# A change to a kernel

A Trainium2 kernel in Tile. Each change is traced through the code before it is run; then its result is given, and at the end why.

## The inputs

From the reference program:

~~~python
kernel_name = 'mk_prb_d1_jaxref_r4_bec8d0'
~~~

The reference program's inputs, by name, type and shape:

~~~text
L0_attn_x: float32 [4, 2048, 256]
L0_attn_Wq: float32 [256, 1024]
L0_attn_Wk: float32 [256, 1024]
L0_attn_Wv: float32 [256, 512]
L0_attn_Wo: float32 [512, 256]
L0_attn_Wg: float32 [256, 8]
L0_attn_bg: float32 [8]
L0_attn_Wog: float32 [256, 512]
L0_ffn_gate_w: float32 [64, 256]
L0_ffn_gate_bias: float32 [64]
L0_ffn_w_gate: float32 [64, 256, 128]
L0_ffn_w_up: float32 [64, 256, 128]
L0_ffn_w_down: float32 [64, 128, 256]
~~~

## The kernel

This version passes the check below. Parts that the changes do not touch are left out, as marked.

~~~python
from contextlib import ExitStack
import concourse.bass as bass
import concourse.tile as tile
from concourse import mybir
from concourse.masks import make_identity
from concourse._compat import with_exitstack
F32 = mybir.dt.float32
F32R = mybir.dt.float32r
F16 = mybir.dt.float16
BF16 = mybir.dt.bfloat16
I32 = mybir.dt.int32
AF = mybir.ActivationFunctionType
ALU = mybir.AluOpType
AX = mybir.AxisListType
PSUM = bass.MemoryType.PSUM
DRAM = bass.MemoryType.DRAM
P = 128
NT = 8192
NTL = NT // 128
D = 256
SEQ = 2048
H, DK, DV = 8, 128, 64
E, CAP, I = 64, 256, 128
G, TG, K = 8, 4, 8
SCALE = 2.5
GATE_NORM = 16.0
EPS = 1e-5
RT = 4
RB = RT * P
NB = NT // RB
S = 256
NS = NT // S
NCK = S // P
XW = D + E
ROWS = NT + P
UMIN = -40.0
# ... lines 37 to 51 stand in the diff
AHEAD = 2
EXPERTS = 4.7
def bc(ap, axis, n):
    a = ap.unsqueeze(axis)
    shape = list(a.shape)
    shape[axis] = n
    return a.to_broadcast(shape)
@with_exitstack
def gla_moe_kernel(ctx: ExitStack, tc: tile.TileContext, x, Wq, Wk, Wv, Wo, Wg, bg, Wog,
                   gate_wT, gate_bias, w_gate, w_up, w_down, out):
    nc = tc.nc
    xf = x.flatten_outer_dims()
    of = out.flatten_outer_dims()
    const = ctx.enter_context(tc.tile_pool(name="const", bufs=1))
    wts = ctx.enter_context(tc.tile_pool(name="wts", bufs=1))
    dram = ctx.enter_context(tc.tile_pool(name="dram", bufs=1, space=DRAM))
# ... lines 68 to 79 stand in the diff
    tmpc = setup.enter_context(tc.tile_pool(name="tmpc", bufs=1))
    ones = tmpc.tile([P, P], F32, name="ones")
    nc.vector.memset(ones, 1.0)
    u_le = const.tile([P, P], F32, name="u_le")
    nc.gpsimd.affine_select(out=u_le, in_=ones, pattern=[[1, P]], compare_op=ALU.is_ge,
                            fill=0.0, base=0, channel_multiplier=-1)
# ... lines 86 to 114 stand in the diff
    sq = const.tile([P, 6], F32, name="sq")
    nc.vector.memset(sq, 0.0)
    fit = const.tile([P, 6], F32, name="fit")
    unfit = const.tile([P, 6], F32, name="unfit")
    undo = const.tile([P, 1], F32, name="undo")
    def squares(j, t):
        n = t.shape[1] * t.shape[2]
        junk = stg1.tile([P, n], BF16, tag="junk", name="junk")
        nc.scalar.activation(junk, t.rearrange("p c n -> p (c n)"), AF.Square, accum_out=sq[:, j:j + 1])
    def fit_scales(js, tot):
        n = js.stop - js.start
        n2 = stg1.tile([P, n], F32, tag="n2", name="n2")
        nc.vector.tensor_reduce(n2, tot, axis=AX.X, op=ALU.add)
        y = stg1.tile([P, n], I32, tag="y", name="y")
        nc.vector.tensor_scalar(y, n2.bitcast(I32), 24, None, ALU.logical_shift_right)
        nc.vector.tensor_scalar(fit[:, js].bitcast(I32), y, -2.0 ** 23, 204 * 2.0 ** 23, ALU.mult, ALU.add)
        nc.vector.tensor_scalar(unfit[:, js].bitcast(I32), y, 2.0 ** 23, 40 * 2.0 ** 23, ALU.mult, ALU.add)
    def fit_small(j0, j1):
        js = slice(j0, j1)
        tot = ps["pj"].tile([P, j1 - j0], F32, tag="pj", name="tot")
        for k, u in enumerate((u_le, u_gt)):
# ... lines 136 to 138 left out
    def load_weight(name, j, w, n, pause=False):
        parts = []
        for i, c in enumerate(range(0, n, 512)):
            staged[0] += 1
            pool, tag = ((qk, "k"), (qk, "qt"), (ktp, "kt"))[staged[0] % 3]
            t = pool.tile([P, 2, 512], F32, tag=tag, name=f"{name}_f{i}")
            parts.append((slice(c, c + 512), t))
            def load(t=t, c=c):
                nc.sync.dma_start(out=t, in_=w.rearrange("(c p) n -> p c n", p=P)[:, :, c:c + 512])
            if not (pause and c):
                load()
        hl = tuple(wts.tile([P, 2, n], F16, name=f"{name}_{k}") for k in "hl")
        raw[name] = (j, parts) + hl
        return load
    def fit_weight(name):
# ... lines 154 to 160 stand in the diff
                                               stop=(i + c == len(parts))).ins
        fit_scales(slice(j, j + 1), tot)
    def split(hi, lo, t, scale):
        return (nc.scalar.activation(hi, t, AF.Copy, scale=scale).ins,
                nc.vector.scalar_tensor_tensor(lo, in0=t, scalar=scale, in1=hi,
                                               op0=ALU.mult, op1=ALU.subtract).ins)
    def split_weight(name, half=None):
        j, parts, hi, lo = raw[name]
        for i, (cs_, t) in enumerate(parts):
            if half in (None, i):
                made["hi " + name], made["lo " + name] = split(hi[:, :, cs_], lo[:, :, cs_], t, fit[:, j:j + 1])
        if half != 1:
            wparts[name] = (hi, lo)
    def split_wo(t):
        nc.vector.tensor_tensor(undo, unfit[:, WQ:WQ + 1], unfit[:, WK:WK + 1], ALU.mult)
        nc.vector.tensor_tensor(undo, undo, unfit[:, WV:WV + 1], ALU.mult)
        nc.vector.tensor_scalar(undo, undo, 0.5 / (QFIT * KFIT * VFIT), None, ALU.mult)
        hi = wts.tile([P, 4, D], F32R, name="wo_h")
        lo = wts.tile([P, 4, D], F32R, name="wo_l")
        split(hi, lo, t, undo)
        wparts["wo"] = (hi, lo)
        yield True
    xsp = ctx.enter_context(tc.tile_pool(name="xsp", bufs=2))
    qk = ctx.enter_context(tc.tile_pool(name="qk", bufs=2))
    ktp = ctx.enter_context(tc.tile_pool(name="ktp", bufs=2))
    elp = ctx.enter_context(tc.tile_pool(name="elp", bufs=3))
    ogp = ctx.enter_context(tc.tile_pool(name="ogp", bufs=2))
    dcp = ctx.enter_context(tc.tile_pool(name="dcp", bufs=2))
    vp_ = ctx.enter_context(tc.tile_pool(name="vp", bufs=3))
    smp = ctx.enter_context(tc.tile_pool(name="smp", bufs=4))
    w2 = ctx.enter_context(tc.tile_pool(name="w2", bufs=2))
    w1 = ctx.enter_context(tc.tile_pool(name="w1", bufs=1))
    ps_at = ctx.enter_context(tc.tile_pool(name="ps_at", bufs=1, space=PSUM))
    ps = {}
    def share_banks(n):
        if ps:
            ps.pop("stack").close()
        ps["stack"] = ctx.enter_context(ExitStack())
        ps["pj"] = ps["stack"].enter_context(tc.tile_pool(name=f"ps_pj{n}", bufs=n, space=PSUM))
        ps["mo"] = ps["stack"].enter_context(tc.tile_pool(name=f"ps_mo{n}", bufs=6 - n, space=PSUM))
    share_banks(4)
    def product(out_, a, b, first=True, last=True):
        nc.tensor.matmul(out_, lhsT=a[0], rhs=b[0], start=first, stop=False)
        nc.tensor.matmul(out_, lhsT=a[0], rhs=b[1], start=False, stop=False)
        return nc.tensor.matmul(out_, lhsT=a[1], rhs=b[0], start=False, stop=last).ins
    routing = ExitStack()
    r2 = routing.enter_context(tc.tile_pool(name="r2", bufs=2))
    r3 = routing.enter_context(tc.tile_pool(name="r3", bufs=3))
    dk = routing.enter_context(tc.tile_pool(name="dk", bufs=1))
    t5 = routing.enter_context(tc.tile_pool(name="t5", bufs=4))
# ... lines 211 to 216 stand in the diff
    sloti = r1.tile([P, 2], I32, name="sloti")
    nc.gpsimd.iota(sloti, pattern=[[P, 2]], base=0, channel_multiplier=1)
    nc.vector.tensor_copy(slot, sloti)
    srowi = r1.tile([P, CAP], I32, name="srowi")
    nc.gpsimd.iota(srowi, pattern=[[1, CAP]], base=0, channel_multiplier=0)
    nc.vector.tensor_copy(srow, srowi)
    nc.gpsimd.memset(cex, 0.0)
    for t in dd_t:
        nc.gpsimd.memset(t, 0.0)
        nc.gpsimd.memset(t[0:NTL, :, P:], float(P))
        nc.gpsimd.memset(t[0:1, :, P:], 0.0)
    zcnt = r1.tile([E, P], F16, name="zcnt")
    nc.vector.memset(zcnt, 0.0)
    lastc = r1.tile([E, NTL + 1], F16, name="lastc")
    nc.vector.memset(lastc[:, 0:1], 0.0)
    tri = r1.tile([P, G, G], F32, name="tri")
    nc.vector.memset(tri, 1.0)
    nc.gpsimd.affine_select(out=tri, in_=tri,
                            pattern=[[1, G], [-1, G]], compare_op=ALU.is_gt,
                            fill=0.0, base=0, channel_multiplier=0)
# ... lines 237 to 244 stand in the diff
        xt = r2.tile([P, RT, D], F32, name="xt")
        src = xf[rows, :].rearrange("(t p) d -> p t d", p=P)
        n = 2 if b == 0 else RT
        for t in range(0, RT, n):
            nc.sync.dma_start(out=xt[:, t:t + n], in_=src[:, t:t + n])
        batch[b] = {"xt": xt}
    def front(b):
        rows = slice(b * RB, (b + 1) * RB)
        xt = batch[b].pop("xt")
        st = r2.tile([P, RT, 6], F32, name="st")
        mv = r2.tile([P, RT, 2], F32, name="mv")
        for t in range(RT):
            nc.vector.bn_stats(out=st[:, t, :], in_=xt[:, t, :])
        for t in range(RT):
            nc.vector.bn_aggr(out=mv[:, t, :], in_=st[:, t, :])
        va = r2.tile([P, RT], F32, name="va")
        nc.vector.tensor_scalar(va, mv[:, :, 1], EPS, XFIT ** -2, ALU.add, ALU.mult)
        yi = r2.tile([P, RT], I32, name="yi")
        nc.vector.tensor_scalar(yi, va.bitcast(I32), 1, None, ALU.logical_shift_right)
        rstd = r2.tile([P, RT], F32, name="rstd")
        nc.vector.tensor_scalar(rstd.bitcast(I32), yi, -1.0, float(0x5f3759df), ALU.mult, ALU.add)
        yield True
        nt = r2.tile([P, RT], F32, name="nt")
        nb = r2.tile([P, RT], F32, name="nb")
        x16 = r1.tile([P, RT, 2, D], F16, name="x16")
        flat = x16.rearrange("p t a d -> p t (a d)")
        xT = r2.tile([P, RT, 2, 2, P], F16, name="xT")
        if b < 2:
            for _ in range(3):
                nc.vector.tensor_tensor(nt, rstd, rstd, ALU.mult)
                nc.vector.scalar_tensor_tensor(nt, in0=nt, scalar=-0.5, in1=va, op0=ALU.mult, op1=ALU.mult)
                nc.vector.scalar_tensor_tensor(rstd, in0=nt, scalar=1.5, in1=rstd, op0=ALU.add, op1=ALU.mult)
            nc.vector.scalar_tensor_tensor(nb, in0=mv[:, :, 0], scalar=-1.0, in1=rstd,
                                           op0=ALU.mult, op1=ALU.mult)
        else:
            for _ in range(3):
                nc.gpsimd.tensor_tensor(nt, rstd, rstd, ALU.mult)
                nc.gpsimd.tensor_tensor(nt, nt, va, ALU.mult)
                nc.gpsimd.tensor_scalar(nt, nt, -0.5, 1.5, ALU.mult, ALU.add)
                nc.gpsimd.tensor_tensor(rstd, rstd, nt, ALU.mult)
            nc.gpsimd.tensor_tensor(nb, mv[:, :, 0], rstd, ALU.mult)
            nc.gpsimd.tensor_scalar(nb, nb, -1.0, None, ALU.mult)
        if b < 2:
            for t in range(RT):
                made["hi"] = nc.scalar.activation(x16[:, t, 0, :], xt[:, t, :], AF.Identity,
                                                  bias=nb[:, t:t + 1], scale=rstd[:, t:t + 1]).ins
                xn = t5.tile([P, D], F32, tag="t5", name="xn")
                nc.vector.tensor_scalar(xn, xt[:, t, :], rstd[:, t:t + 1], nb[:, t:t + 1], ALU.mult, ALU.add)
                made["xn"] = nc.vector.tensor_tensor(x16[:, t, 1, :], xn, x16[:, t, 0, :], ALU.subtract).ins
        else:
            yield True
            for t in range(RT):
                nc.scalar.activation(xt[:, t, :], xt[:, t, :], AF.Identity,
                                     bias=nb[:, t:t + 1], scale=rstd[:, t:t + 1])
            yield True
            nc.scalar.copy(x16[:, :, 0, :], xt)
            nc.gpsimd.tensor_tensor(x16[:, :, 1, :], xt, x16[:, :, 0, :], ALU.subtract)
        n = 2 if b == 0 else RT
        for t in range(0, RT, n):
            made["xT"] = nc.sync.dma_start(
                out=xT[:, t:t + n].rearrange("p t a c i -> p (t a c) i"),
                in_=flat[:, t:t + n].rearrange("p t k -> p (t k)"), transpose=True).ins
        nc.sync.dma_start(out=xw_d[rows, 0:D].rearrange("(t p) d -> p t d", p=P),
                          in_=flat.bitcast(F32))
        yield True
        stored = nc.sync.dma_start(out=xT_d[b], in_=xT)
        with tc.issue_after(stored.ins):
            nc.sync.dma_start(out=of[rows, :], in_=xf[rows, :])
        batch[b]["xT"] = xT
        if 0 < b < NB - 1:
            load_x(b + 1)
        for _ in range(6 if b > 2 else 1):
            yield True
        lg = ps["mo"].tile([P, RT, E + H], F32, tag="mo", name="lg")
        for t in range(RT):
# ... lines 320 to 326 stand in the diff
        sc = r3.tile([P, RT, E], F32, name="sc")
        nc.scalar.activation(sc, lg[:, :, 0:E], AF.Sigmoid, scale=unfit[:, GATE:GATE + 1])
        batch[b]["sc"] = sc
        yield True
# ... lines 331 to 385 stand in the diff
        sfc = r1.tile([P, RT * G, G], F32, name="sfc")
        nc.gpsimd.tensor_tensor(sfc.rearrange("p (t g) k -> p t (g k)", t=RT), sc,
                                bc(gbias, 1, RT), ALU.add)
        h1 = r1.tile([P, RT * G, 4], F32, name="h1")
        l1 = r1.tile([P, RT * G, 4], F32, name="l1")
        nc.vector.tensor_tensor(h1, sfc[:, :, 0:4], sfc[:, :, 4:8], ALU.max)
        nc.vector.tensor_tensor(l1, sfc[:, :, 0:4], sfc[:, :, 4:8], ALU.min)
        hi, lo = h1, l1
        for n in (2, 1):
            h2 = r1.tile([P, RT * G, n], F32, name=f"h2_{n}")
            m2 = r1.tile([P, RT * G, n], F32, name=f"m2_{n}")
            l2 = r1.tile([P, RT * G, n], F32, name=f"l2_{n}")
# ... lines 398 to 402 left out
        gs = r1.tile([P, RT, G], F32, name="gs")
        nc.vector.tensor_tensor(gs.rearrange("p t g -> p (t g)"), hi[:, :, 0], lo[:, :, 0], ALU.add)
        yield True
        ga = bc(gs, 2, G)
        gb = bc(gs, 3, G)
# ... lines 408 to 411 left out
        nc.gpsimd.tensor_tensor(ce, ce, bc(tri, 1, RT), ALU.mult)
        nc.gpsimd.tensor_tensor(cg, cg, ce, ALU.add)
        rank = r1.tile([P, RT * G], F32, name="rank")
        nc.vector.tensor_reduce(rank, cg.rearrange("p t a b -> p (t a) b"), AX.X, ALU.add)
        gm = r1.tile([P, RT * G], F32, name="gm")
        nc.vector.tensor_scalar(gm, rank, TG - 0.5, None, ALU.is_lt)
        pen = r1.tile([P, RT * G], F32, name="pen")
        nc.vector.tensor_scalar(pen, gm, BIG, -BIG, ALU.mult, ALU.add)
        tmp = t5.tile([P, RT * G, G], F32, tag="t5", name="tmp")
        nc.gpsimd.tensor_tensor(tmp, sfc, bc(gm, 2, G), ALU.mult)
        nc.gpsimd.tensor_tensor(tmp, tmp, bc(pen, 2, G), ALU.add)
        yield True
        tmf = tmp.rearrange("p (t g) k -> p t (g k)", t=RT)
        m8 = r1.tile([P, RT, 8], F32, name="m8")
        rep = t5.tile([P, RT, E], F32, tag="t5", name="rep")
# ... lines 427 to 431 left out
        sel = r2.tile([P, RT, E], BF16, name="sel")
        nc.vector.tensor_tensor(sel, tmf, rep, ALU.not_equal)
        yield True
        cp = ps["mo"].tile([E, RT, P], F32, tag="mo", name="cp")
# ... lines 436 to 439 left out
        seen = r2.tile([E, 1], F32, name="seen")
        cr = r2.tile([E, RT, P], F16, name="cr")
# ... lines 442 to 444 left out
        else:
            nc.vector.tensor_scalar(seen, cp[:, RT - 1, P - 1:P], batch["seen"], None, ALU.add)
            nc.vector.tensor_scalar(cr, cp, batch["seen"], FULL, ALU.add, ALU.min)
        batch["seen"] = seen
        nc.gpsimd.tensor_copy(lastc[:, 1 + b * RT:1 + (b + 1) * RT], cr[:, :, P - 1])
        nc.sync.dma_start(
            out=cnt_d[(1 + b * RT) * E:(1 + (b + 1) * RT) * E, :].rearrange("(t e) i -> e t i", e=E), in_=cr)
        yield True
        ws = t5.tile([P, RT, E], F32, tag="t5", name="ws")
        nc.gpsimd.tensor_tensor(ws, sc, sel, ALU.mult)
        wsum = r1.tile([P, RT], F32, name="wsum")
        nc.vector.tensor_reduce(wsum, ws, AX.X, ALU.add)
        nc.vector.tensor_scalar(wsum, wsum, 1e-20, XFIT ** 2 / (SCALE * 0.5), ALU.add, ALU.mult)
        wr = r1.tile([P, RT], F32, name="wr")
        nc.vector.reciprocal(wr, wsum)
        nc.gpsimd.tensor_tensor(ws, ws, bc(wr, 2, E), ALU.mult)
        nc.sync.dma_start(out=xw_d[rows, D:XW].rearrange("(t p) e -> p t e", p=P), in_=ws)
        yield True
        del batch[b]
        yield True
    def lists():
        lct = ps["mo"].tile([NTL, E], F16, tag="mo", name="lct")
        nc.tensor.transpose(lct, lastc[:, 0:NTL], identh[0:E, 0:E])
        nc.vector.tensor_copy(cex[0:NTL], lct)
        yield True
    moe = {}
    def in_turn(issue):
        with tc.issue_after(moe["turn"]) if "turn" in moe else ExitStack():
            moe["turn"] = issue().ins
        return moe["turn"]
    def steps(g):
        both = []
        for t in range(2):
            c = moe["m1"].tile([NTL, NF, P], F16, name=f"c{t}")
            nc.sync.dma_start(out=c, in_=cnt_d[t * E:(t + NTL) * E, :].rearrange(
                "(t e) i -> t e i", e=E)[:, g * NF:(g + 1) * NF, :])
            both.append(c)
        nc.vector.tensor_tensor(dd_t[g % 2][0:NTL, :, 0:P], both[1], both[0], ALU.subtract)
    def find(e):
        m2 = moe["m2"]
        before = m2.tile([P, CAP], F16, name="before")
        nc.vector.tensor_scalar(before, srow, cex[:, e:e + 1], None, ALU.is_ge)
        row = ps["mo"].tile([P, 2, P + 1], F32, tag="mo", name="row")
# ... lines 488 to 492 left out
        for f in range(2):
            nc.vector.tensor_scalar(le_[:, f], row[:, f, 0:P], slot[:, f:f + 1], None, ALU.is_le, ALU.add,
                                    accum_out=place[:, f:f + 1])
        nc.vector.tensor_tensor(idx[:, e], row[:, :, P], place, ALU.add)
    def look(e):
        if e < E:
# ... lines 499 to 501 left out
    def fetch(e):
        xe = moe["w4"].tile([P, 2, XW], F32, name="xe", bufs=5)
# ... lines 504 to 507 left out
        return dict(xe=xe)
    def expert_weights(e, m):
        w = moe["w4"].tile([P, 6, I], F32, name="w", bufs=3)
# ... lines 511 to 514 left out
    def expert_in(e, m):
        xt = ps["mo"].tile([P, 2, 2, 2, P], F16, tag="mo", name="xet")
# ... lines 517 to 522 left out
        w3, m1 = moe["w3"], moe["m1"]
# ... lines 524 to 530 left out
        m.update(wh=wh, wl=wl, xh=xh, xl=xl)
        moe["late"].append((nc.vector, wl, m["w"], wh))
    def expert_mid(e, m):
        wh, wl, xh, xl = m["wh"], m["wl"], m["xh"], m["xl"]
        gu = ps["mo"].tile([P, 2, CAP], F32, tag="mo", name="gu")
# ... lines 536 to 539 left out
        hs = moe["m1"].tile([P, CAP], F32, name="hs")
        nc.scalar.activation(hs, gu[:, 0, :], AF.Tanh, scale=0.5 / XFIT)
        nc.vector.scalar_tensor_tensor(hs, in0=hs, scalar=1.0, in1=gu[:, 0, :],
                                       op0=ALU.add, op1=ALU.mult)
        nc.vector.tensor_tensor(hs, hs, gu[:, 1, :], ALU.mult)
        m["hs"] = hs
    def expert_split(e, m):
        hh = moe["m2"].tile([P, CAP], F32R, name="hh")
        hl = moe["m2"].tile([P, CAP], F32R, name="hl")
        nc.scalar.copy(hh, m["hs"])
        moe["late"].append((nc.vector, hl, m["hs"], hh))
        m["h"] = (hh, hl)
    def expert_out(e, m):
        wh, wl = (m[k][:, 4:6].rearrange("p c i -> p (c i)") for k in ("wh", "wl"))
        hh, hl = m["h"]
        yp = ps["mo"].tile([P, 2, D], F32, tag="mo", name="yp")
        for f in range(2):
            fs = slice(f * P, (f + 1) * P)
            product(yp[:, f, :], (hh[:, fs], hl[:, fs]), (wh, wl))
        y = moe["m2"].tile([P, 2, D], F32, name="y", bufs=4)
        for f in range(2):
            nc.scalar.activation(y[:, f, :], yp[:, f, :], AF.Copy, scale=m["xe"][:, f, D + e:D + e + 1])
        m["y"] = y
    adds = []
    def behind_adds(ins):
        for a in adds[-2:]:
            tc.add_manual_dep(ins, a.name, mybir.DependencyInfo(
                mybir.DependencyClass.Sync, mybir.DependencyReason.DATA), reason="adds")
    def expert_add(e, m):
        two = [in_turn(lambda: nc.gpsimd.indirect_dma_start(
            out=of, out_offset=bass.IndirectOffsetOnAxis(ap=idx[:, e, f:f + 1], axis=0),
            in_=m["y"][:, f, :], in_offset=None, compute_op=ALU.add,
            bounds_check=NT - 1, oob_is_err=False)) for f in range(2)]
        for ins in two:
            behind_adds(ins)
# ... lines 575 to 577 left out
    def expert_late():
        for eng, lo, full, hi in moe["late"]:
            eng.tensor_tensor(lo, full, hi, ALU.subtract)
        moe["late"] = []
    def expert_step(new):
        q = list(moe["at"])
        if new and moe["next"] < E:
            e = moe["next"]
            moe["at"].append([e, fetch(e), 0])
            moe["next"] += 1
            look(e + AHEAD + 1)
        mids = []
        for it in q:
# ... lines 591 to 594 left out
            if st == 2:
                mids.append((e, m))
# ... lines 597 to 599 left out
        moe["at"] = [it for it in moe["at"] if it[2] < len(expert_stages)]
# ... lines 601 to 604 left out
    def step():
        now = clock[0]
        clock[0] += 1
        with ExitStack() as es:
            if len(anchor) > 1:
                es.enter_context(tc.issue_after(anchor[-2]))
            for it in list(side):
                if it[0] <= now and next(it[1], None) is None:
                    side.remove(it)
        if "at" in moe:
            owed[0] += EXPERTS / STEPS
            new = owed[0] >= 1.0
            if new:
                owed[0] -= 1.0
            expert_late()
            if new or moe["next"] >= E:
# ... lines 621 to 627 stand in the diff
        if s == 0:
            xs = batch[0]["xT"][:, 0:NCK]
        else:
# ... lines 631 to 658 stand in the diff
        pj = ps["pj"].tile([P, NCK, 2, P], F32, tag="pj", name="pj")
        for i in range(2):
            cs_ = slice(col0 + i * n, col0 + (i + 1) * n)
            for c in range(2):
                made["pj"] = product(pj[:, :, i, :], (wh[:, c, cs_], wl[:, c, cs_]), (xh[:, :, c, :], xl[:, :, c, :]),
                                     c == 0, c == 1)
        return pj.rearrange("p c h t -> p c (h t)")
    def two_heads(t, i):
        return t[:, :, 2 * i:2 * i + 2, :].rearrange("p c h t -> p c (h t)")
    def gate(s, i):
        if i == 0:
            blk[s]["og"] = ogp.tile([P, NCK, 4, P], F32, name="og")
        pj = project(s, "wog", i * 2 * P, P)
        nc.scalar.activation(two_heads(blk[s]["og"], i), pj, AF.Tanh, scale=og_fit)
    def values(s, ck):
        B = blk[s]
        b, c0 = s // 2, (s % 2) * NCK
        xh, xl = B["x"]
        vp = ps["pj"].tile([P, H, DV], F32, tag="pj", name="pj")
        for c in range(2):
            product(vp.rearrange("p h v -> p (h v)"), (xh[:, ck, c, :], xl[:, ck, c, :]),
                    (wparts["wv"][0][:, c, :], wparts["wv"][1][:, c, :]), c == 0, c == 1)
        v = vp_.tile([P, H, DV], F32, name="v")
        nc.scalar.activation(v, vp, AF.Copy, scale=VFIT)
        B["v"][ck] = v
        if (s * NCK + ck + 1) % (SEQ // P):
# ... lines 685 to 691 stand in the diff
    def queries(s, half, i):
        B = blk[s]
        if i == 0:
# ... lines 695 to 710 stand in the diff
            B["k"][half] = qk.tile([P, NCK, 2, 4, P], F16, name="k")
        k = B["k"][half]
        pj = project(s, "wk", (half * 4 + 2 * i) * DK, DK)
        split(two_heads(k[:, :, 0], i), two_heads(k[:, :, 1], i), pj, DK ** -0.5 * KFIT)
        if i == 1:
            kt = ktp.tile([P, NCK * 2 * 4, P], F16, name="kt")
            made["kt"] = nc.sync.dma_start(out=kt, in_=k.rearrange("p c a h t -> p (c a h t)"), transpose=True).ins
            B["kt"][half] = kt
    def unit_a(s, half, ck):
        B = blk[s]
# ... lines 721 to 735 stand in the diff
        if (s, half, ck) == (NS - 1, 1, 1):
            sp = ps["mo"].tile([P, 4, P], F32, tag="mo", name="sp")
        else:
            sp = ps_at.tile([P, 4, P], F32, name="sp", bufs=1)
        for i in range(4):
            product(sp[:, i, :], (k[:, ck, 0, i, :], k[:, ck, 1, i, :]), (qh[:, ck, i, :], ql[:, ck, i, :]))
        B["dc", half, ck], B["sp"] = dc, sp
    def unit_m(s, half, ck):
        B = blk[s]
        dc = B["dc", half, ck]
        anchor.append(nc.vector.tensor_tensor(dc, B["sp"], dc, ALU.mult).ins)
    state = [None, None]
    def unit_d(s, half, ck):
        B = blk[s]
        ch = s * NCK + ck
        first = ch % (SEQ // P) == 0
        last = (ch + 1) % (SEQ // P) == 0
        h0 = half * 4
        v, dc, qt = B["v"][ck], B["dc", half, ck], B["q"][half][2]
        od = ps_at.tile([P, 2, 2 * P], F32, name="od", bufs=1)
        op = od[:, 0].rearrange("p (j i) -> p j i", j=2)
        dp = od[:, 1].rearrange("p (h v) -> p h v", h=4)
        for j in range(2):
            for i in range(2):
                nc.tensor.matmul(op[i * DV:(i + 1) * DV, j, :], lhsT=v[:, h0 + 2 * j + i, :],
                                 rhs=dc[:, 2 * j + i, :], start=True, stop=first)
            if not first:
                for i in range(2):
                    nc.tensor.matmul(op[i * DV:(i + 1) * DV, j, :], lhsT=state[half][:, 2 * j + i, :],
                                     rhs=qt[:, ck, 2 * j + i, :], start=False, stop=True)
        if not last:
            kt, vw = B["kt"][half][:, ck * 8:ck * 8 + 8], B["vw"][ck]
            for i in range(4):
                product(dp[:, i, :], (kt[:, i, :], kt[:, 4 + i, :]),
                        tuple(t[:, h0 + i, :] for t in vw))
        if half == 0:
            B["oT"][ck] = vp_.tile([P, 4, P], F32, name="oT")
        nc.vector.scalar_tensor_tensor(
            B["oT"][ck][:, half * 2:half * 2 + 2, :], in0=B["og"][:, ck, half * 2:half * 2 + 2, :],
            scalar=1.0, in1=op, op0=ALU.add, op1=ALU.mult)
        if last:
            return
        new = w2.tile([P, 4, DV], F32, tag=f"state{half}", name=f"state{half}")
# ... lines 779 to 785 stand in the diff
        B = blk[s]
        oh_ = w2.tile([P, 4, P], F32R, name="oh")
        ol_ = w2.tile([P, 4, P], F32R, name="ol")
        nc.scalar.copy(oh_, B["oT"][ck])
        B["aux"].tensor_tensor(ol_, B["oT"][ck], oh_, ALU.subtract)
        B["oT"][ck] = (oh_, ol_)
    def output(s, ck):
        B = blk[s]
        if ck == 0:
            B["res"] = w2.tile([P, NCK, D], F32, name="res")
        oh_, ol_ = B["oT"][ck]
        rp = ps["pj"].tile([P, D], F32, tag="pj", name="pj")
# ... lines 798 to 800 left out
        nc.scalar.copy(B["res"][:, ck, :], rp)
    def finish(s):
        res = blk[s]["res"]
        rows = slice(s * S, (s + 1) * S)
        if s < NS - 1:
            behind_adds(nc.gpsimd.dma_start(out=of[rows, :].rearrange("(t p) d -> p t d", p=P), in_=res,
                                            accum_op=ALU.add).ins)
        else:
            mo = xsp.tile([P, NCK, D], F32, tag="xs", name="mo")
            dst = of[rows, :].rearrange("(t p) d -> p t d", p=P)
            with tc.issue_after(made["kt"]):
                behind_adds(nc.sync.dma_start(out=mo, in_=dst).ins)
            for t in range(NCK):
                nc.vector.tensor_tensor(mo[:, t], mo[:, t], res[:, t], ALU.add)
                behind_adds(nc.sync.dma_start(out=dst[:, t], in_=mo[:, t]).ins)
        del blk[s]
# ... lines 817 to 824 stand in the diff
        else:
            keys(s, 1, 0)
        unit_m(s, 0, 0)
        step()
        if n:
            keys(s, 1, 0)
        else:
            keys(s, 1, 1)
        step()
# ... lines 834 to 837 left out
        step()
        if s:
            finish(s - 1)
        unit_a(s, 0, 1)
        queries(s, 1, 1 if n else 0)
        unit_m(s, 0, 1)
        step()
        if n:
            keys(s, 1, 1)
# ... lines 847 to 853 stand in the diff
        step()
        if not n:
            unit_a(s, 1, 0)
            unit_m(s, 1, 0)
            unit_a(s, 1, 1)
            unit_d(s, 1, 0)
            split_o(s, 0)
            unit_m(s, 1, 1)
            output(s, 0)
# ... lines 863 to 885 left out
        split_o(s, 1)
        step()
    load_x(0)
    gw = stg.tile([P, 2, E], F32, name="gate_f")
    nc.sync.dma_start(out=gw, in_=gate_wT.rearrange("(c p) e -> p c e", p=P))
    wg = stg.tile([P, 2, H], F32, name="wg_f")
    nc.sync.dma_start(out=wg, in_=Wg.rearrange("(c p) h -> p c h", p=P))
    nc.sync.dma_start(out=brow, in_=bg.partition_broadcast(P))
    load_weight("wog", WOG, Wog, H * DV)
# ... lines 895 to 902 stand in the diff
    nc.vector.tensor_scalar(brow, brow, 1.0 / GATE_NORM, None, ALU.mult)
    squares(WOG, raw["wog"][1][0][1])
    f0 = front(0)
    for _ in range(3):
        next(f0)
    zrow = stg1.tile([P, XW], F32, name="zrow")
    nc.vector.memset(zrow, 0.0)
    with tc.issue_after(made["xT"]):
        later()
        nc.sync.dma_start(out=xw_d[NT:ROWS, :], in_=zrow)
        nc.sync.dma_start(out=cnt_d[0:E, :], in_=zcnt)
        load_x(1)
    fit_small(WOG, WG + 1)
    with tc.issue_after(made["hi"]):
        for j, t, cs_ in ((GATE, gw, slice(0, E)), (WG, wg, slice(E, E + H))):
            split(gwz[:, 0, :, cs_], gwz[:, 1, :, cs_], t, fit[:, j:j + 1])
        split_weight("wog")
    og_fit = const.tile([P, 1], F32, name="og_fit")
    nc.vector.tensor_scalar(og_fit, unfit[:, WOG:WOG + 1], 0.5, None, ALU.mult)
# ... lines 922 to 927 left out
    begin_block(0)
    after = tc.issue_after
    with after(made["lg"]):
        fit_weight("wq")
    with after(made["tot"]), after(made["ln"]):
        split_weight("wq", 0)
        gate(0, 0)
        gate(0, 1)
    with after(made["pj"]), after(made["hi wq"]):
        next(d0)
        next(d0)
        fit_weight("wk")
    with after(made["cs"]), after(made["exp"]):
# ... lines 941 to 956 stand in the diff
    with after(made["lo wk"]), after(made["hi wk"]):
        split_weight("wq", 1)
        split_weight("wk", 1)
    values(0, 1)
    wo_f = ogp.tile([P, 4, D], F32, tag="og", name="wo_f")
    with after(blk[0]["loaded"].ins):
        nc.sync.dma_start(out=wo_f, in_=Wo.rearrange("(c p) n -> p c n", p=P))
    side.append((2, split_wo(wo_f)))
    def start_front(b):
        return 0 if b < 2 else 6 if b == 2 else (b - 2) * STEPS
    for b in range(NB):
        if b:
            f = front(b)
            side.append((start_front(b), f))
            if b == 1:
                next(f)
        side.append((b * STEPS + (6 if b else 0), back(b)))
        for i, (b0, nb_) in enumerate(DGROUPS):
            if i and b0 + nb_ - 1 == b:
                side.append((start_front(b) + (11 if b > 2 else 6), decays(i)))
    for s in range(NS):
        if not side and "at" not in moe:
# ... lines 979 to 982 left out
            moe["w4"] = ctx.enter_context(tc.tile_pool(name="w4", bufs=2))
            moe["w3"] = ctx.enter_context(tc.tile_pool(name="w3", bufs=3))
            moe["m2"] = ctx.enter_context(tc.tile_pool(name="m2", bufs=2))
            moe["m1"] = ctx.enter_context(tc.tile_pool(name="m1", bufs=1))
            moe["next"], moe["at"], moe["late"] = 0, [], []
# ... lines 988 to 995 left out
def kernel(**inputs):
# ... lines 997 to 1003 left out
    for name in _INS:
# ... lines 1005 to 1009 left out
        args.append(nc.dram_tensor(f"in_{name}_dram", a.shape, _mybir.dt.from_np(a.dtype),
# ... lines 1011 to 1016 left out
~~~

## The check

Each version is built for the chip and then run in the instruction-level simulator with its race detector on. The run must end, and the outputs must be finite and agree with the reference within bounds. A version can fail by a data race, a semaphore race, a deadlock, NaN or inf, wrong values, a read of memory that it has not written, or a refusal by the build. The simulator fills memory that was never written with NaN and refuses most reads of bytes that still belong to an earlier tile. Tile gives a tile its slot at its first write; tiles of one tag take their slots in the order in which the code first writes them, while other ready work may be reordered; a deadlock over slots is found when the kernel is built. The race detector takes semaphore waits and drains, with what follows from them, as order. Queue order serves between TensorE's matmuls and transposes, except in the row-tile case below; on another engine it does not order a compute instruction's write after an earlier compute instruction's read, whatever the distance. It also counts as data races, when nothing orders them, two engines on one PSUM bank and 32-partition quadrant, reads included; two matmuls from different row tiles of one tiling mode into one bank and quadrant; and two Pool instructions in which different Q7 cores both read or both write the same 16 partitions, the cores being counted from each operand's start partition. A wait on an engine's compute instruction covers its earlier compute instructions. Most reads of SBUF or PSUM bytes last written under another tensor's name are refused, padding included.

## Change 1, to the kernel above

~~~diff
--- before.py
+++ after.py
@@ -37,15 +37,13 @@
 SMIN = 4.248354255291589e-18
 LMIN = -104.0
 BIG = 1e30
-CGRID = 1.5 * 2.0 ** 14
 XFIT = 2.0 ** 10
 QFIT = 2.0 ** -14
 KFIT = 2.0 ** -11
 VFIT = 2.0 ** -14
 FULL = 1024.0
-NPART = 3
-NJ = NPART * H
-KL = 2 * NJ + 2 * NPART
+GQ = 4
+Q = P // GQ
 DGROUPS = ((0, 1), (1, 1), (2, 2), (4, 4), (8, 4), (12, 4))
 STEPS = 12
 NF = 4
@@ -68,12 +66,9 @@
     xw_d = dram.tile([ROWS, XW], F32, name="xw_d")
     cnt_d = dram.tile([(NTL + 1) * E, P], F16, name="cnt_d")
     xT_d = [dram.tile([P, RT, 2, 2, P], F16, name=f"xT_d{b}") for b in range(NB)]
-    el_d = [dram.tile([n * H * RT, P], F32, name=f"el_d{b}") for b, n in DGROUPS]
-    lt_d = [dram.tile([2 * NPART, H, RT, P], BF16, name=f"lt_d{b}") for b in range(NB)]
+    la_d = [dram.tile([GQ, n * RT * H, P], F32, name=f"la_d{b}") for b, n in DGROUPS]
     ident = const.tile([P, P], F32, name="ident")
     make_identity(nc, ident)
-    identb = const.tile([P, P], BF16, name="identb")
-    nc.vector.tensor_copy(identb, ident)
     identh = const.tile([P, P], F16, name="identh")
     nc.vector.tensor_copy(identh, ident)
     setup = ExitStack()
@@ -86,29 +81,21 @@
     u_gt = const.tile([P, P], F32, name="u_gt")
     nc.gpsimd.affine_select(out=u_gt, in_=ones, pattern=[[-1, P]], compare_op=ALU.is_gt,
                             fill=0.0, base=0, channel_multiplier=1)
-    w_end = const.tile([P, NB, H, RT], F32, name="w_end")
+    NZ = NB * RT * H
+    wc = const.tile([P, 2, NZ], F32, name="wc")
+    ln = const.tile([P, 2, NZ], F32, name="ln")
     idx = const.tile([P, E, 2], I32, name="idx")
     cex = const.tile([P, E], F32, name="cex")
     slot = const.tile([P, 2], F32, name="slot")
     srow = const.tile([P, CAP], F16, name="srow")
     dd_t = [const.tile([P, NF, P + 2], F16, name=f"dd{i}") for i in range(2)]
-    mz = tmpc.tile([P, H], BF16, name="mz")
-    nc.vector.memset(mz, 0.0)
-    for q0 in (0, NJ + 2 * NPART):
-        for m in range(NPART):
-            nc.gpsimd.affine_select(out=mz, in_=mz, pattern=[[-1, H]],
-                                    compare_op=ALU.not_equal, fill=-1.0, base=-(q0 + 8 * m),
-                                    channel_multiplier=1)
-    NM = 4
-    mv_t = [const.tile([P, H, P], BF16, name=f"mv{i}") for i in range(NM)]
-    aj_t = [const.tile([P, NCK, P], BF16, name=f"aj{i}") for i in range(2)]
-    nc.gpsimd.tensor_copy(mv_t[0], bc(mz, 2, P))
-    for t in aj_t:
-        nc.vector.memset(t, 1.0)
     setup.close()
     onesb = const.tile([P, P], BF16, name="onesb")
     nc.vector.memset(onesb, 1.0)
     wparts = {}
+    by_head = dict(b=NB, t=RT)
+    w_end, wall_ = (wc[:, k].rearrange("p (b t h) -> p b t h", **by_head) for k in range(2))
+    lq, nl = (ln[:, k].rearrange("p (b t h) -> p b t h", **by_head) for k in range(2))
     raw = {}
     made = {}
     WQ, WK, WV, WOG, GATE, WG = range(6)
@@ -154,7 +141,7 @@
         j, parts = raw[name][:2]
         tot = ps["pj"].tile([P, 512], F32, tag="pj", name="tot")
         for i, (_, t) in enumerate(parts):
-            s2 = elp.tile([P, 2, 512], BF16, tag="el", name="s2")
+            s2 = elp.tile([P, 2, 512], BF16, tag="la", name="s2")
             (nc.vector if name == "wk" and i else nc.gpsimd).tensor_tensor(s2, t, t, ALU.mult)
             for c in range(2):
                 made["tot"] = nc.tensor.matmul(tot, lhsT=onesb, rhs=s2[:, c], start=(i + c == 0),
@@ -211,6 +198,14 @@
     r1 = routing.enter_context(tc.tile_pool(name="r1", bufs=1))
     stg = routing.enter_context(tc.tile_pool(name="stg", bufs=1))
     stg1 = routing.enter_context(tc.tile_pool(name="stg1", bufs=1))
+    tq = r1.tile([P, GQ, P], F32, name="tq")
+    for g in range(GQ):
+        nc.vector.tensor_scalar(tq[:, g], u_le, u_le[:, g * Q:g * Q + 1], None, ALU.subtract)
+    uq = r1.tile([P, 4, P], F32, name="uq")
+    nc.vector.tensor_copy(uq[:, 0], u_gt)
+    nc.vector.memset(uq[:, 1], 1.0)
+    nc.vector.tensor_copy(uq[:, 2].rearrange("p (g i) -> p g i", g=GQ), bc(u_le[:, 0:P:Q], 2, Q))
+    nc.vector.tensor_tensor(uq[:, 3], uq[:, 2], u_le, ALU.subtract)
     lad = r1.tile([P, RT, P], BF16, name="lad")
     nc.vector.memset(lad, 1.0)
     nc.vector.tensor_copy(lad[:, 0], u_le)
@@ -237,8 +232,8 @@
     gwz = r1.tile([P, 2, 2, E + H], F16, name="gwz")
     gbias = r1.tile([P, E], F32, name="gbias")
     brow = r1.tile([P, H], F32, name="brow")
-    zs = r1.tile([P, NB, H, RT], F32, name="zs")
-    sg = r1.tile([P, NB, H, RT], F32, name="sg")
+    zs = r1.tile([P, NB, RT, H], F32, name="zs")
+    sg = r1.tile([P, NB, RT, H], F32, name="sg")
     batch = {}
     def load_x(b):
         rows = slice(b * RB, (b + 1) * RB)
@@ -320,7 +315,7 @@
             for c in range(2):
                 made["lg"] = product(lg[:, t, :], (xT[:, t, 0, c, :], xT[:, t, 1, c, :]),
                                      (gwz[:, 0, c, :], gwz[:, 1, c, :]), c == 0, c == 1)
-        nc.vector.scalar_tensor_tensor(zs[:, b].rearrange("p h t -> p t h"), in0=lg[:, :, E:E + H],
+        nc.vector.scalar_tensor_tensor(zs[:, b], in0=lg[:, :, E:E + H],
                                        scalar=unfit[:, WG:WG + 1], in1=bc(brow, 1, RT),
                                        op0=ALU.mult, op1=ALU.add)
         nc.scalar.activation(sg[:, b], zs[:, b], AF.Sigmoid)
@@ -331,55 +326,29 @@
     def decays(gi):
         b0, nb_ = DGROUPS[gi]
         n = nb_ * H * RT
-        z = zs[:, b0:b0 + nb_].rearrange("p b h t -> p (b h t)")
-        sm = sg[:, b0:b0 + nb_].rearrange("p b h t -> p (b h t)")
+        z = zs[:, b0:b0 + nb_].rearrange("p b t h -> p (b t h)")
+        sm = sg[:, b0:b0 + nb_].rearrange("p b t h -> p (b t h)")
         nc.vector.tensor_scalar(sm, sm, SMIN, None, ALU.max)
         made["ln"] = nc.scalar.activation(sm, sm, AF.Ln).ins
         nc.vector.tensor_scalar(z, z, -UMIN, 0.0, ALU.add, ALU.min)
         nc.vector.tensor_scalar(z, z, LMIN - UMIN, None, ALU.max)
         yield True
         nc.vector.tensor_tensor(z, z, sm, ALU.add)
-        g = dk.tile([P, 2, n], F32, tag="g", name="g")
-        nc.vector.tensor_scalar(g[:, 0, :], z, CGRID, CGRID, ALU.add, ALU.subtract)
-        made["g"] = nc.vector.tensor_tensor(g[:, 1, :], z, g[:, 0, :], ALU.subtract).ins
         yield True
         cs = ps["mo"].tile([P, 4, n], F32, tag="mo", name="cs")
-        nc.tensor.matmul(cs[:, 0:2, :].rearrange("p a n -> p (a n)"), lhsT=u_le,
-                         rhs=g.rearrange("p a n -> p (a n)"), start=True, stop=True)
-        for q in range(2):
-            nc.tensor.matmul(cs[:, 3, :], lhsT=u_le, rhs=g[:, q, :], start=(q == 0), stop=(q == 1))
-        made["cs"] = nc.tensor.matmul(cs[:, 2, :], lhsT=u_gt, rhs=z, start=True, stop=True).ins
-        le = dk.tile([P, n], F32, tag="le", name="le")
-        made["le"] = nc.scalar.activation(le.rearrange("p (b t h) -> p b h t", b=nb_, t=RT),
-                                          cs[:, 3, :].rearrange("p (b h t) -> p b h t", b=nb_, t=RT), AF.Exp).ins
-        made["exp"] = nc.scalar.activation(w_end[:, b0:b0 + nb_].rearrange("p b h t -> p (b h t)"),
-                                           cs[:, 2, :], AF.Exp).ins
-        lt = dk.tile([P, 2, nb_, NPART, H * RT], BF16, tag="lt", name="lt")
-        rs = dk.tile([P, 2, n], F32, tag="g", name="rs")
-        by_batch = dict(b=nb_)
-        c4 = cs[:, 0:2, :].rearrange("p a (b n) -> p a b n", **by_batch)
-        r4 = rs.rearrange("p a (b n) -> p a b n", **by_batch)
-        nc.vector.tensor_copy(lt[:, :, :, 0, :], c4)
-        nc.vector.tensor_tensor(r4, c4, lt[:, :, :, 0, :], ALU.subtract)
-        nc.vector.tensor_copy(lt[:, :, :, 1, :], r4)
-        nc.vector.tensor_tensor(r4, r4, lt[:, :, :, 1, :], ALU.subtract)
-        made["lt2"] = nc.vector.tensor_copy(lt[:, :, :, 2, :], r4).ins
-        yield True
-        ep = ps["mo"].tile([n, P], F32, tag="mo", name="ep")
-        nc.tensor.transpose(ep, le, ident)
-        els = dk.tile([n, P], F32, tag="ls", name="els")
-        nc.vector.tensor_copy(els, ep)
-        nc.sync.dma_start(out=el_d[gi], in_=els)
-        NR = NPART * H * RT
-        for i in range(nb_):
-            b = b0 + i
-            lp = ps["mo"].tile([NR, 2, P], BF16, tag="mo", name="ltp")
-            for q in range(2):
-                made["ltp"] = nc.tensor.transpose(lp[:, q, :], lt[:, q, i].rearrange("p a n -> p (a n)"), identb).ins
-            lts = r2.tile([NR, 2, P], BF16, name="lts")
-            made["lts"] = nc.vector.tensor_copy(lts, lp).ins
-            made["lt"] = nc.sync.dma_start(out=lt_d[b].rearrange("(q a) h c i -> (a h c) q i", q=2), in_=lts).ins
-            yield True
+        for k in range(4):
+            made["cs"] = nc.tensor.matmul(cs[:, k, :], lhsT=uq[:, k], rhs=z, start=True, stop=True).ins
+        cols = slice(b0 * RT * H, b0 * RT * H + n)
+        made["exp"] = nc.scalar.activation(wc[:, :, cols], cs[:, 0:2], AF.Exp).ins
+        nc.vector.tensor_copy(ln[:, :, cols], cs[:, 2:4])
+        yield True
+        ep = ps["mo"].tile([n, GQ, P], F32, tag="mo", name="ep")
+        made["ep"] = nc.tensor.matmul(ep.rearrange("n g i -> n (g i)"), lhsT=z,
+                                      rhs=tq.rearrange("p g i -> p (g i)"), start=True, stop=True).ins
+        las = dk.tile([n, GQ, P], F32, tag="las", name="las")
+        made["las"] = nc.vector.tensor_copy(las, ep).ins
+        nc.sync.dma_start(out=la_d[gi].rearrange("g n i -> n g i"), in_=las)
+        yield True
     def back(b):
         rows = slice(b * RB, (b + 1) * RB)
         sc = batch[b]["sc"]
@@ -621,7 +590,7 @@
                 expert_step(new)
     blk = {}
     def begin_block(s):
-        blk[s] = dict(el=[None, None], wall=[None, None], q=[None, None], k=[None, None], kt=[None, None],
+        blk[s] = dict(la=[None, None], q=[None, None], k=[None, None], kt=[None, None],
                       v=[None] * NCK, vw=[None] * NCK, oT=[None] * NCK)
         blk[s]["aux"] = nc.gpsimd if s < NB else nc.vector
         b, c0 = s // 2, (s % 2) * NCK
@@ -631,28 +600,16 @@
             xs = xsp.tile([P, NCK, 2, 2, P], F16, name="xs")
             nc.sync.dma_start(out=xs, in_=xT_d[b][:, c0:c0 + NCK])
         blk[s]["x"] = xs[:, :, 0], xs[:, :, 1]
-    def load_block(s):
-        if s:
-            begin_block(s)
+    def load_la(s, half):
         b, c0 = s // 2, (s % 2) * NCK
-        aj = aj_t[s % 2]
-        lt = lt_d[b].rearrange("a h c i -> (a h) c i")
-        nc.sync.dma_start(out=aj[0:NJ], in_=lt[0:NJ, c0:c0 + NCK, :])
-        nc.sync.dma_start(out=aj[NJ + 2 * NPART:KL], in_=lt[NJ:2 * NJ, c0:c0 + NCK, :])
-        mv = []
-        for ck in range(NCK):
-            t = mv_t[(s * NCK + ck) % NM]
-            loaded = nc.sync.dma_start(out=t[NJ:NJ + 2 * NPART], in_=lt_d[b][:, :, c0 + ck, :])
-            mv.append(t)
-        blk[s].update(loaded=loaded, aj=aj, mv=mv)
-    def load_el(s, half):
-        b, c0 = s // 2, (s % 2) * NCK
-        el = elp.tile([P, NCK, 4, P], F32, name="el")
+        la = elp.tile([P, NCK, 4, P], F32, tag="la", name="la")
         gi = max(i for i, g in enumerate(DGROUPS) if g[0] <= b)
         r0 = ((b - DGROUPS[gi][0]) * RT + c0) * H
-        src = el_d[gi][r0:r0 + NCK * H, :].rearrange("(c h) i -> c (h i)", h=H)[:, half * 4 * P:(half + 1) * 4 * P]
-        nc.sync.dma_start(out=el.rearrange("p c h t -> p c (h t)"), in_=src.partition_broadcast(P))
-        blk[s]["el"][half] = el
+        src = la_d[gi][:, r0:r0 + NCK * H, :].rearrange("g (c h) i -> g c (h i)", h=H)[:, :, half * 4 * P:(half + 1) * 4 * P]
+        for g in range(GQ):
+            blk[s]["loaded"] = nc.sync.dma_start(out=la[g * Q:(g + 1) * Q].rearrange("p c h t -> p c (h t)"),
+                                                 in_=src[g].partition_broadcast(Q))
+        blk[s]["la"][half] = la
     def project(s, name, col0, n):
         wh, wl = wparts[name]
         xh, xl = blk[s]["x"]
@@ -685,7 +642,7 @@
             vwh = vp_.tile([P, H, DV], F16, name="vwh")
             vwl = vp_.tile([P, H, DV], F16, name="vwl")
             vw = w1.tile([P, H, DV], F32, name="vw")
-            B["aux"].tensor_tensor(vw, v, bc(w_end[:, b, :, c0 + ck], 2, DV), ALU.mult)
+            B["aux"].tensor_tensor(vw, v, bc(w_end[:, b, c0 + ck, :], 2, DV), ALU.mult)
             nc.scalar.copy(vwh, vw)
             B["aux"].tensor_tensor(vwl, vw, vwh, ALU.subtract)
             B["vw"][ck] = (vwh, vwl)
@@ -695,16 +652,17 @@
             B["q"][half] = tuple(qk.tile([P, NCK, 4, P], dt, name=n)
                                  for n, dt in (("qh", F16), ("ql", F16), ("qt", F32)))
         qh, ql, qt = (two_heads(t, i) for t in B["q"][half])
-        el = B["el"][half]
+        b, c0 = s // 2, (s % 2) * NCK
+        el = elp.tile([P, NCK, 2, P], F32, tag="el", name="el", bufs=2)
+        for ck in range(NCK):
+            for h in range(2):
+                hh = half * 4 + 2 * i + h
+                nc.scalar.activation(el[:, ck, h], B["la"][half][:, ck, 2 * i + h], AF.Exp,
+                                     bias=lq[:, b, c0 + ck, hh:hh + 1])
         pj = project(s, "wq", (half * 4 + 2 * i) * DK, DK)
         split(qh, ql, pj, QFIT)
-        read = nc.vector.scalar_tensor_tensor(qt, in0=pj, scalar=QFIT, in1=two_heads(el, i),
+        nc.vector.scalar_tensor_tensor(qt, in0=pj, scalar=QFIT, in1=el.rearrange("p c h t -> p c (h t)"),
                                        op0=ALU.mult, op1=ALU.mult)
-        if i == 1:
-            wall = smp.tile([P, NCK, 4], F32, name="wall")
-            with tc.issue_after(read.ins):
-                B["aux"].tensor_copy(wall, el[:, :, :, P - 1])
-            B["wall"][half] = wall
     def keys(s, half, i):
         B = blk[s]
         if i == 0:
@@ -721,15 +679,12 @@
         qh, ql, _ = B["q"][half]
         k = B["k"][half]
         h0 = half * 4
-        lp = ps["pj"].tile([P, 4, P], F32, tag="pj", name="lp")
-        nc.tensor.matmul(lp.rearrange("p h i -> p (h i)"), lhsT=B["aj"][:, ck, :],
-                         rhs=B["mv"][ck][:, h0:h0 + 4, :].rearrange("p h i -> p (h i)"),
-                         start=True, stop=True)
+        b, c = s // 2, (s % 2) * NCK + ck
         dc = dcp.tile([P, 4, P], F32, name="dc")
-        nc.scalar.activation(dc, lp, AF.Relu, scale=-1.0)
-        nc.scalar.activation(dc, dc, AF.Exp, scale=-1.0)
+        for i in range(4):
+            nc.scalar.activation(dc[:, i], B["la"][half][:, ck, i], AF.Exp, bias=nl[:, b, c, h0 + i:h0 + i + 1])
         if "at" in moe:
-            nc.vector.tensor_tensor(dc, dc, bc(u_le, 1, 4), ALU.mult)
+            nc.vector.scalar_tensor_tensor(dc, in0=dc, scalar=1.0, in1=bc(u_le, 1, 4), op0=ALU.min, op1=ALU.mult)
         else:
             nc.gpsimd.affine_select(out=dc, in_=dc, pattern=[[0, 4], [1, P]], compare_op=ALU.is_ge,
                                     fill=0.0, base=0, channel_multiplier=-1)
@@ -779,7 +734,8 @@
         if first:
             nc.vector.tensor_copy(new, dp)
         else:
-            B["aux"].tensor_tensor(new, state[half], bc(B["wall"][half][:, ck, :], 2, DV), ALU.mult)
+            B["aux"].tensor_tensor(new, state[half], bc(wall_[:, s // 2, (s % 2) * NCK + ck, h0:h0 + 4], 2, DV),
+                                   ALU.mult)
             nc.vector.tensor_tensor(new, new, dp, ALU.add)
         state[half] = new
     def split_o(s, ck):
@@ -817,8 +773,8 @@
     def block(s):
         n = s + 1 < NS
         if n:
-            load_block(s + 1)
-            load_el(s + 1, 0)
+            begin_block(s + 1)
+            load_la(s + 1, 0)
         unit_a(s, 0, 0)
         if n:
             queries(s, 1, 0)
@@ -847,7 +803,7 @@
         else:
             queries(s, 1, 1)
         if n:
-            load_el(s + 1, 1)
+            load_la(s + 1, 1)
             gate(s + 1, 0)
         step()
         unit_d(s, 0, 1)
@@ -895,8 +851,6 @@
     load_weight("wv", WV, Wv, H * DV)
     load_weight("wq", WQ, Wq, H * DK)
     later = load_weight("wk", WK, Wk, H * DK, True)
-    for t in mv_t[1:]:
-        nc.sync.dma_start(out=t, in_=mv_t[0])
     squares(GATE, gw)
     nc.vector.tensor_scalar(wg, wg, 1.0 / GATE_NORM, None, ALU.mult)
     squares(WG, wg)
@@ -941,16 +895,15 @@
         values(0, 0)
     for _ in d0:
         pass
-    load_block(0)
+    load_la(0, 0)
+    load_la(0, 1)
     with after(blk[0]["loaded"].ins):
-        load_el(0, 0)
-        load_el(0, 1)
         nc.sync.dma_start(out=gbias, in_=gate_bias.partition_broadcast(P))
     with after(made["cs"]), after(made["exp"]):
         queries(0, 0, 0)
-    with after(made["exp"]), after(made["lts"]):
+    with after(made["exp"]), after(made["las"]):
         split_weight("wk", 0)
-    with after(made["ltp"]):
+    with after(made["ep"]):
         queries(0, 0, 1)
         keys(0, 0, 0)
         keys(0, 0, 1)
~~~

### Trace

1. Hunks in order.
- Constants: `GQ = 4`, `Q = 32` replace the grid and part constants.
- DRAM: `la_d` [4, n·32, 128] F32 replaces `el_d`, `lt_d`; `identb` goes.
- Const pool: `wc`, `ln` [P, 2, 512] F32 replace `w_end`, `mz`, `mv_t`, `aj_t`; views `w_end, wall_, lq, nl` in (b t h) order.
- `s2` moves to tag "la".
- New `tq`, `uq` [P, 4, 128] F32 in `r1`.
- `zs`, `sg` become (b t h).
- `decays`: four matmuls into `cs`, Exp into `wc`, copy into `ln`, one matmul into `ep`, copy to `las`, DMA to `la_d`.
- `load_la` replaces `load_block` and `load_el`: four 32-partition broadcast DMAs.
- `values`: `w_end` index order.
- `queries`: `el` computed by Exp with bias `lq`; `wall` removed.
- `unit_a`: `dc` by Exp with bias `nl`; min in one branch.
- `unit_d`: `wall_`; block and prologue calls renamed.

2. Masks. `u_le[p,i]` is 1 for i ≥ p, `u_gt[p,i]` is 1 for p > i. Let L_i = Σ_{p≤i} z_p. Each z is ln(sigmoid) plus a term ≤ 0, so z ≤ 0 up to table error. `tq[p,g,i] = u_le[p,i] − u_le[p,32g]`, so `ep[n,g,i] = L_i − L_{32g}`. The `cs` slices: k=0 gives Σ_{p>i} z_p, k=1 gives L_127 on every partition, k=2 gives L_{32·(j//32)} on partition j, k=3 gives L_{32·(j//32)} − L_j. `u_le[:, 0:P:Q]` selects columns 0, 32, 64, 96, shape [P,4], broadcast to [P,4,32], which equals the output view.

3. Algebra of the consumers. Partition j of `la` holds L_i − L_{32g(j)}, because `la[g * Q:(g + 1) * Q]` is loaded from `src[g]`. In `queries`, the bias `lq` = `ln[:,0]` = `cs[:,2]` gives exp(L_i) on every partition, the old `el`. The exponent is ≤ 0 up to rounding. In `unit_a`, the bias `nl` = `cs[:,3]` gives exp(L_i − L_j). `wall_` = exp(L_127) is what `el[:, :, :, P - 1]` held. All three agree with the removed code for i ≥ j.

4. Indices. Group 3 is (4,4): n = 128, `cols` = 128:256. Group 5 is (12,4): 384:512 = NZ. Block s = 9 gives b = 4, c0 = 2, gi = 3, r0 = 16; rows 16:32 are t = 2,3 of batch 4 in (t h) order, which is the order of z's columns. s = 31 gives r0 = (3·4+2)·8 = 112, rows 112:128, in bounds.

5. PSUM. `cs` is 4·128·4 = 2048 B at the largest, one bank. Each of the four matmuls has `start=True, stop=True` on its own columns; the Trainium skill, "PSUM — Partial Sum Buffer", states that a first matmul clears bits and not data, so the earlier slices survive. `ep` is [n, 512] F32, 2048 B, one matmul of 512 columns. Does ScalarE's read of `cs[:, 0:2]` collide with VectorE's read of `cs[:, 2:4]`? Both are the same bank, and the same page counts reads against reads. Tile serialises two engines on one bank within a tensor, and the removed code had the same pair on `cs` (`le` Exp against the `lt` copies); both reads are of the one tile `cs`, so the wait is emitted.

6. Writers before readers. `tq`, `uq` are written in setup from `u_le`, `u_gt` in `const`; all four slices of `uq` are written. `wc` and `ln` columns of a group are written in the same segment of `decays` that wrote `w_end` before. `la_d[gi]` is stored one segment later, where `el_d[gi]` was stored. `load_la` stands where `load_el` stood, so trace order is kept. With the lost `yield`s, `next(d0)` twice still ends after the `cs` segment only if one `next` came earlier: the old code had yields after the clamp and after `g`, the new code has them at the same two places, so `made["cs"]` and `made["exp"]` appear at the same call. `made["las"]`, `made["ep"]` exist after `for _ in d0`. Lines 922 to 927 are left out and may name other keys.

7. Slots of tag "la" (3 buffers). `s2` for wq and wk come first and are freed by the `tot` matmuls. `la` now lives until `unit_a(s, half, 1)`. At `load_la(s + 1, 0)` the live tiles are la(s,0), la(s,1) and the new one: three. `load_la(s + 1, 1)` follows `unit_a(s, 0, 1)`, the last reader of la(s,0), so its slot comes free. The next, la(s+2,0), needs la(s,1) finished; lines 863 to 885 are left out, and the printed last-block branch shows `unit_a(s, 1, ·)` inside the block. No cycle shows.

8. Space per partition. `const` loses `w_end` 2048, `mv_t` 4·2048, `aj_t` 2·512, `identb` 256 = 11520 B and gains 8192 B: −3328. `elp` had 3·4096 and now adds 2·2048: +4096. `r1` gains 4096; `dk` falls from 4096 + 512 + 1536 + 512 to 2048; `lts` 2·512 goes. The net is about +770 B for lasting pools and −1500 B for routing pools. The total cannot be formed.

9. Can `dc` overflow? The removed lines were `AF.Relu, scale=-1.0` then `AF.Exp, scale=-1.0`, which clamped the exponent to ≤ 0. The new Exp has no clamp. For i < j the exponent is L_i − L_j = Σ_{i<p≤j} |z_p| > 0, over up to 127 tokens. fp32 exp overflows above about 88.7, that is a mean |z| above 0.70 for i = 0, j = 127.

10. Size of z. It is ln sigmoid(u) with u = (x̂·Wg + bg)/16, from `wg` and `brow` scaled by `1.0 / GATE_NORM` before the sigmoid; no later division appears in `decays`. For u near 0, |z| = ln 2 = 0.693, and 127·0.693 = 88.03, against ln(FLT_MAX) = 88.72. Since −ln sigmoid(u) ≈ 0.693 − u/2 + u²/8, the sum is 88.03 − Σu/2 + Σu²/8. Overflow needs about 0.69 more: a mean u of −0.011 or a spread in u of about 0.2 suffices. There are 64 chunks × 8 heads = 512 draws. With u of spread σ per token, Σu/2 has spread 5.6σ; the largest of 512 is about 3 spreads, 17σ, so σ ≥ 0.04 overflows. The input distributions are not shown; Wg of scale 1/√256 gives σ = 1/16 = 0.06, which overflows, while scale 0.02 gives σ = 0.02, which reaches about 88.4 and does not, unless `bg` is negative.

11. What follows an inf. Only masked positions (i < j) overflow. In the `affine_select` branch the inf is replaced by `fill=0.0`. In the other branch `op0=ALU.min` with 1.0 turns inf to 1 before the product with `u_le`, giving 0. No NaN reaches `unit_m`, and the outputs stay finite. The inf exists only in `dc` between Exp and mask; the check lists inf "on the way" as a failure, and whether the simulator stops on such an intermediate the Trainium skill does not say.

12. Accuracy. The exact three-part bf16 sums give way to fp32 sums of magnitude up to 88, with error near 1e-5 in the exponent; terms that matter lie near the diagonal, where the per-32 reference point keeps magnitudes below about 22. That is a relative error of a few 1e-6, likely within bounds.

13. Weighing. No race, slot cycle or unwritten read shows. The leading risk is the unclamped Exp in `unit_a`: the exponent reaches 88.03 at u = 0 and a small spread carries it past 88.72, writing inf to `dc` from early blocks on. The masks remove it, but it turns up on the way. Refusal for space ranks below. The forecast is an inf in `dc`, with a pass close behind.

Verdict before the run: it produces NaN or inf (chance of passing: 42 in 100).

### Result

The version produced NaN or inf.

~~~text
NonfiniteError: dt.float32@la_462_set:[[1024, 128], [1, 128]]_acted has 34 nonfinite elements, 0.20751953125%
~~~

## Trying a fix

Steps 9 and 10 found it. The message's `[[1024, 128], [1, 128]]` is one head of `la` in `unit_a`, read by the Exp with bias `nl`; 34 of 16384 results are nonfinite. The exponent needs its ceiling of 0 before Exp; the later masks come too late.

~~~diff
--- before.py
+++ after.py
@@ -206,5 +206,5 @@
     nc.vector.memset(uq[:, 1], 1.0)
     nc.vector.tensor_copy(uq[:, 2].rearrange("p (g i) -> p g i", g=GQ), bc(u_le[:, 0:P:Q], 2, Q))
-    nc.vector.tensor_tensor(uq[:, 3], uq[:, 2], u_le, ALU.subtract)
+    nc.vector.tensor_tensor(uq[:, 3], u_le, uq[:, 2], ALU.subtract)
     lad = r1.tile([P, RT, P], BF16, name="lad")
     nc.vector.memset(lad, 1.0)
@@ -683,5 +683,7 @@
         dc = dcp.tile([P, 4, P], F32, name="dc")
         for i in range(4):
-            nc.scalar.activation(dc[:, i], B["la"][half][:, ck, i], AF.Exp, bias=nl[:, b, c, h0 + i:h0 + i + 1])
+            nc.scalar.activation(dc[:, i], B["la"][half][:, ck, i], AF.Relu, scale=-1.0,
+                                 bias=nl[:, b, c, h0 + i:h0 + i + 1])
+        nc.scalar.activation(dc, dc, AF.Exp, scale=-1.0)
         if "at" in moe:
             nc.vector.scalar_tensor_tensor(dc, in0=dc, scalar=1.0, in1=bc(u_le, 1, 4), op0=ALU.min, op1=ALU.mult)
~~~

With `uq[:, 3]` negated, `nl` holds L_j − L_ref, so Relu gives max(L_j − L_i, 0) and Exp with scale -1.0 stays between 0 and 1. Only `unit_a` reads `nl`. In `queries` the exponent is at most rounding above 0. No tile is added, and ScalarE still writes `dc` first; one Exp per unit is new. What remains is a race or an error of values that the early stop hid, judged less likely than a pass. Chance of passing: 80 in 100.

The patched version passed the check.

The pass confirms that a ceiling on the exponent ends the stop; the patched version was not run on a chip. The pattern in the message alone does not tell `unit_a` from `queries`, whose Exp reads a slice of `la` of the same shape. That Exp was left as it was and the run passed, which leaves the one in `unit_a`. The patch cures the fault: the Relu bounds masked positions too, and `dc` never holds an inf. It gives up the direct Exp of `la` for four Relus and one Exp, leaving `op0=ALU.min` redundant. A VectorE add and min before the Exp was another place to mend. The two hunks were not tested apart.

## Why change 1 failed

The deciding rule comes from the message: a nonfinite activation result stops the run, even if it is masked later. Before the change, the `AF.Relu, scale=-1.0` step kept masked positions finite as well.

By the code only the checker objects: `fill=0.0`, or the min with 1.0 and the product with `u_le`, would erase an inf before `unit_m` (not run on a chip).

The trace in hindsight. Steps 9 and 10 decided it: the lost Relu clamp, and 88.03 against 88.72.

Step 8 is false: "`dk` falls from 4096 + 512 + 1536 + 512". Tag "g" is [P, 2, 128] F32, 1024 B, so `dk` falls from 3584 to 2048, and the routing pools change by 4096 − 1536 − 1024 = +1536 B, not "−1500 B". The step also leaves out the removed `wall`, four buffers of 32 B in `smp`, so the lasting pools change by about +640 B, not "+770 B". Step 1 places `mz` under "Const pool"; it was in `tmpc`. Step 11 quotes the check as listing inf "on the way"; the check as printed says only "NaN or inf" and asks for finite outputs, and it was the message that showed that an intermediate counts.

The first result settles step 10's guess about unprinted inputs (they overflow), step 11's doubt (the simulator stops on the intermediate) and space (the build went through). Steps 6 and 7 rested on left-out lines; the pass of the patched version, which keeps their tiles and order of loads, shows no fault there. Step 13's "from early blocks on" is not shown by the message.

To carry over. When a change removes a clamp before an Exp, or leaves a triangular mask after it, bound the exponent on the masked positions too: tokens in the chunk times the per-token log decay, against 88.72 for fp32. This check stops on a nonfinite activation result even when a later instruction would overwrite it.
